# A change to a kernel

A Trainium2 kernel in raw Bass. Each change is traced through the code before it is run; then its result is given, and at the end why.

## The inputs

From the reference program:

~~~python
kernel_name = 'mk_adj_preln_d2_adj_128_7fbbe4'
~~~

The reference program's inputs, by name, type and shape:

~~~text
x: float32 [16, 1024, 128]
adj: float32 [16, 1024, 1024]
nodemask: int32 [16, 1024]
L0_gnn_W0: float32 [128, 128]
L0_gnn_b0: float32 [128]
L0_gnn_W1: float32 [128, 128]
L0_gnn_b1: float32 [128]
L0_gnn_W2: float32 [128, 128]
L0_gnn_b2: float32 [128]
L1_gnn_Wr1: float32 [128, 128]
L1_gnn_Wx1: float32 [128, 128]
L1_gnn_b1: float32 [128]
L1_gnn_g1: float32 [128]
L1_gnn_be1: float32 [128]
L1_gnn_Wr2: float32 [128, 128]
L1_gnn_Wx2: float32 [128, 128]
L1_gnn_b2: float32 [128]
L1_gnn_g2: float32 [128]
L1_gnn_be2: float32 [128]
L1_gnn_Wr3: float32 [128, 128]
L1_gnn_Wx3: float32 [128, 128]
L1_gnn_b3: float32 [128]
L1_gnn_g3: float32 [128]
L1_gnn_be3: float32 [128]
L1_gnn_Wl: float32 [384, 128]
L1_gnn_bl: float32 [128]
~~~

## The kernel

This version passes the check below. Parts that the changes do not touch are left out, as marked.

~~~python
from contextlib import ExitStack
import numpy as np
import concourse.bass as bass
from concourse import mybir
F32 = mybir.dt.float32
F32R = mybir.dt.float32r
F16 = mybir.dt.float16
BF16 = mybir.dt.bfloat16
FP8 = mybir.dt.float8e4
U8 = mybir.dt.uint8
I32 = mybir.dt.int32
ALU = mybir.AluOpType
# ... lines 13 to 15 left out
N = 1024
D = 128
NK = 8
BANK = 76
MAGIC = 8388608.0
ONE8 = 56.0
ROUNDS = [2, 3, 4, 6, 6, 3, 3, 8]
Q = 4
QUADS = G // Q
PAIRS = True
EW = 4
PACE = 22
AHEAD = 26
MID = 1
SQ = 1
# ... lines 31 to 36 stand in the diff
AGING = 200000
UNITS = [(2 * (u // 6) + u % 2, u % 6 // 2) for u in range(3 * G)]
ORDER = [G - 2, G - 1] + list(range(G - 2))
def bc(ap, n):
    return ap.unsqueeze(2).to_broadcast([ap.shape[0], ap.shape[1], n])
def blk(k):
    return slice(k * 128, k * 128 + 128)
def half(j):
    return slice(j * 512, j * 512 + 512)
def flat2(t):
    return t[:].rearrange("p k d -> p (k d)")
def over_rows(row):
    return row.unsqueeze(1).to_broadcast([128, NK, 128])
class Scope:
    def __init__(self, nc, ctx, name, bank=None):
        self.nc, self.ctx, self.name, self.bank, self.taken = nc, ctx, name, bank, 0
    def sb(self, name, shape, dt=F32):
        return self.ctx.enter_context(self.nc.sbuf_tensor(f"{self.name}_{name}", shape, dt))
    def ps(self, name, shape, dt=F32):
        return self.ctx.enter_context(self.nc.psum_tensor(f"{self.name}_{name}", shape, dt))
    def sems(self, names):
        names = names.split()
        if self.bank is None:
            return {n: self.ctx.enter_context(self.nc.semaphore(f"{self.name}_{n}")) for n in names}
        first, self.taken = self.taken, self.taken + len(names)
        assert self.taken <= len(self.bank)
        return dict(zip(names, self.bank[first:]))
# ... lines 64 to 78 left out
def build(nc, A):
    with ExitStack() as top:
        def sb(name, shape, dt=F32):
            return top.enter_context(nc.sbuf_tensor(name, shape, dt))
        C = {}
        C["ident"] = sb("ident", [128, 128])
        C["ident8"] = sb("ident8", [128, 128], FP8)
# ... lines 86 to 88 left out
        C["steps"] = sb("steps", [128, 2, NK, 6], BF16)
# ... lines 90 to 93 left out
        C["flag"] = sb("flag", [1, 1], I32)
        S = {}
        for n in ("x1", "z1", "z2", "ag1", "ag2"):
            S[n] = nc.dram_tensor(f"scr_{n}", [G, 128, N], F32, kind="Internal").ap()
        S["keep"] = nc.dram_tensor("scr_keep", [G, NK, 128, N], U8, kind="Internal").ap()
        C["bank"] = [[top.enter_context(nc.semaphore(f"bank{b}_{i}")) for i in range(BANK)] for b in range(2)]
        C["h0"], C["xt"] = sb("h0", [128, NK, 128]), sb("xt", [128, NK, 128])
        C["stage"] = sb("stage", [128, 5, 512])
# ... lines 102 to 125 left out
def setup(nc, A, C):
    with ExitStack() as ctx:
        P = Scope(nc, ctx, "s", C["bank"][1])
        S = P.sems("mask ident low upper mine fills sums sel")
        mi = P.sb("mi", [128, 128], I32)
        t = P.sb("t", [128, 2, 128])
        def sp(e):
# ... lines 133 to 147 left out
        def dve(e):
# ... lines 149 to 172 left out
            e.tensor_copy(C["ident8"][:], C["ident"][:], saturate=False)
            e.wait_ge(S["low"], 1)
# ... lines 175 to 183 left out
        self.engine, self.name, self.cost, self.rank = engine, name, cost, rank
        self.after, self.takes, self.frees, self.end = after, takes, frees, None
class Planner:
    def __init__(self):
        self.steps, self.chains = {}, {}
    def add(self, engine, name, cost, rank, after=(), chain=None, takes=None, frees=None):
        after = list(after)
        if chain:
            if chain in self.chains:
                after.append(self.chains[chain])
            self.chains[chain] = (engine,) + name
        self.steps[(engine,) + name] = Step(engine, name, cost, rank, after, takes, frees)
    def transfer(self, name, cost, after=(), chain=None, takes=None, frees=None, rank=3):
        self.add("sp", name, 70, rank, after, chain, takes)
        self.add("dma", name, cost, 0, [("sp",) + name], None, None, frees)
    def order(self, rings):
        steps = self.steps
        todo = {key: len(s.after) for key, s in steps.items()}
        users = {key: [] for key in steps}
        for key, s in steps.items():
# ... lines 204 to 209 stand in the diff
            ready = max((steps[a].end + (SIGNAL if a[0] != s.engine else -TAIL[a[0]]) for a in s.after), default=0)
            waiting[s.engine].append((ready, s))
        def start(ready, s):
            t = max(ready, clock[s.engine])
            if s.takes:
                at = free[s.takes][taken[s.takes] % len(free[s.takes])]
                t = None if at is None else max(t, at + SIGNAL)
            return t
        for s in steps.values():
            if not s.after:
                offer(s)
        for _ in range(len(steps)):
            best = None
            for e in ENGINES:
                for ready, s in waiting[e]:
                    t = start(ready, s)
                    if t is None:
                        continue
                    rank = s.rank - (t - ready) / AGING
                    if best is None or (t, ENGINES.index(e), rank, ready) < best[:4]:
                        best = (t, ENGINES.index(e), rank, ready, s)
            t, s = best[0], best[4]
            e = s.engine
# ... lines 233 to 238 stand in the diff
            clock[e] = t + s.cost
# ... lines 240 to 257 stand in the diff
    bank = []
    def post(u, after):
        add("pe", ("posta", u), 880, 0, after + bank + [("act", "evac", u, 1)])
        add("dve", ("postb", u), 1134, 1, [("pe", "posta", u), ("dma", "xload", UNITS[u][0])])
        transfer(("postb", u), 1400, [("dve", "postb", u)])
        bank[:] = [("dve", "postb", u)]
    def prepare(v):
        g, i = UNITS[v]
        soon, mid = ([("pe", "agg", 16 * (v - 1) + n)] if v else [] for n in (0, MID))
        if v > 1 and UNITS[v - 2][1] == 2:
            post(v - 2, soon)
        if i == 0:
            if g > 1:
                transfer(("lnload", g), 1400, [("pe", "hf", v - 1)], rank=1)
# ... lines 272 to 297 left out
    def agg(idx):
# ... lines 299 to 325 left out
    for idx in range(0, total, 2):
        for n in (idx + 2, idx + 3):
            if n < total:
                cos(n)
            if not PAIRS:
                agg(n - 2)
        if PAIRS:
            agg(idx)
            agg(idx + 1)
def plan_dilation(P):
    add, transfer = P.add, P.transfer
    total = 2 * NK * 3 * G
    fills, rows = [], []
    for n in sorted(range(QUADS * NK), key=lambda n: (n // NK // 2 * NK + n % NK, n // NK % 2)):
        quad, k = divmod(n, NK)
        p, K, prev = quad % 2, ROUNDS[k], block_before(n)
        place = (quad // 2 * (NK + GAP) + k + 0.5 * p) / PACE
# ... lines 343 to 366 stand in the diff
        for r in range(K):
            add("pe", ("rank", n, r), 260, 1, [("dve", "drop", n, r - 1)] if r else ready, None, "D0")
            add("dve", ("rule", n, r), 1290, 3, [("pe", "rank", n, r)] + ([] if r else [("dve", "base", n)] + done))
            add("act", ("rank", n, r), 1365, 1, [("dve", "rule", n, r)], None, None, "D0")
            add("dve", ("drop", n, r), 610, 3, [("act", "rank", n, r)] + ([] if r else [("dve", "cross", n)]))
        add("dve", ("bias", n), 700, 3, [("dve", "rule", n, K - 1)])
        add("dve", ("check", n), 610, 6, [("dve", "drop", n, K - 1)])
        for i in range(Q):
            for j in range(2):
# ... lines 376 to 391 stand in the diff
    plan_dilation(P)
    add = P.add
    add("dve", ("tally", 0), 200, 3, [("dve", "check", n) for n in range(QUADS * NK)])
    add("pe", ("tally", 1), 200, 2, [("dve", "tally", 0)], None, "D1")
    add("dve", ("tally", 1), 200, 3, [("pe", "tally", 1)], None, None, "D1")
# ... lines 397 to 409 stand in the diff
        hT = P.sb("hT", [128, N])
        Hr = [P.sb(f"Hr{i}", [128, NK, 128]) for i in range(2)]
        nh = [P.sb(f"nh{i}", [128, N], F32R) for i in range(2)]
        nl = [P.sb(f"nl{i}", [128, N], F32R) for i in range(2)]
        tmp = C["h0"]
        ew = [P.sb(f"ew{i}", [128, 512]) for i in range(EW)]
        acc = [P.ps(f"acc{i}", [128, 512]) for i in range(2)]
        cos = [P.ps(f"cos{i}", [128, 512]) for i in range(2)]
        pp = P.ps("pp", [128, NK, 128])
# ... lines 419 to 426 stand in the diff
        Au = P.sb("Au", [128, Q, 128], FP8)
        X = [P.sb(f"X{p}", [128, Q, 128], FP8) for p in range(2)]
        Sd = [[P.sb(f"Sd{p}{j}", [128, Q, 128], FP8) for j in range(2)] for p in range(2)]
        vr = [P.sb(f"vr{p}", [128, Q, 128], F16) for p in range(2)]
        base = [P.sb(f"base{p}", [128, Q, 6]) for p in range(2)]
        cnt = [P.sb(f"cnt{p}", [128, Q]) for p in range(2)]
        wb, own = [P.sb(f"wb{p}", [128, Q, 4]) for p in range(2)], P.sb("own", [128, Q])
        v = [P.sb(f"v{i}", [128, 512], F16) for i in range(3)]
        kp = [P.sb(f"kp{i}", [128, 512], FP8) for i in range(3)]
        small = P.sb("small", [128, 2, 9, Q])
# ... lines 437 to 445 stand in the diff
            for kind, *a in steps:
# ... lines 447 to 469 stand in the diff
            e.dma_start(rows[:], A["rows"][0:3, :].partition_broadcast(128)).then_inc(E["w"], 16)
            for kind, *a in plan["sp"]:
                if kind == "adjload":
                    g, k = a
                    if g > 1:
                        e.wait_ge(E["ew"], 16 * (6 * (g // 2 - 1) + 4 + g % 2) + 2 * k + 2)
                    e.dma_start(adj[g % 2][:, k, :], A["adjT"][g, blk(k), :]).then_inc(E[f"adj{g % 2}{k}"], 16)
                elif kind == "lnload":
                    g, = a
                    e.wait_ge(E["tnh"], 6 * (g // 2) + g % 2)
                    e.dma_start(flat2(tmp), A["x"][g]).then_inc(E["xl"], 16)
                elif kind == "xfirst":
                    e.dma_start(flat2(xt), A["x"][a[0]]).then_inc(E["xld"], 16)
                elif kind == "xload":
# ... lines 484 to 488 left out
                        if g == G - 1:
                            e.wait_ge(E["lnr"], G + 1)
                    e.dma_start(flat2(xt), A["x"][g]).then_inc(E["xld"], 16)
                elif kind == "postb":
                    g = UNITS[a[0]][0]
# ... lines 494 to 505 stand in the diff
                    if r > 2:
                        e.wait_ge(T["sign"], nth[("act", "row") + of["sp", "row"][r - 3]])
                    e.dma_start(af[r % 3], A["adj"][n // NK * Q + i, blk(n % NK), half(j)]).then_inc(
# ... lines 509 to 523 stand in the diff
                        C["kpload"], 16)
            e.wait_ge(E["xs"], 16 * (G - 1))
            for c in range(3):
# ... lines 527 to 538 stand in the diff
                    t = e.transpose(pp[:, k, :], src(k), C["ident"][:])
                t.then_inc(done, 1)
            def block_ready(n):
# ... lines 542 to 548 stand in the diff
                    if kind == "base":
                        e.wait_ge(T["b0"], nth["dve", "base", a[0]])
                    elif kind == "rank":
# ... lines 552 to 559 stand in the diff
            users = {"D0": [], "D1": []}
            for step in plan["pe"]:
                kind, *a = step
                if kind == "lnc":
                    g, = a
# ... lines 565 to 592 left out
                elif kind == "cos":
# ... lines 594 to 601 left out
                    e.matmul(cos[j][:], n[:, blk(k)], m[:, half(j)], start=False, stop=False)
                    e.matmul(cos[j][:], m[:, blk(k)], n[:, half(j)], start=False, stop=True).then_inc(E["cos"], 1)
                elif kind == "agg":
# ... lines 605 to 609 left out
                    e.matmul(acc[j][:], Hr[u % 2][:, k, :], ew[idx % EW][:], start=(k == 0),
                             stop=(k == NK - 1)).then_inc(E["agg"], 1)
                elif kind == "base":
                    n, = a
                    k = n % NK
                    block_ready(n)
# ... lines 616 to 624 stand in the diff
                elif kind == "rank":
                    n, r = a
                    p = n // NK % 2
                    if r:
                        e.wait_ge(T["sd"], nth["dve", "drop", n, r - 1])
                    else:
# ... lines 631 to 637 stand in the diff
                    n, i, j = a
                    k, K, p = n % NK, ROUNDS[n % NK], n // NK % 2
                    e.wait_ge(T["sd"], nth["dve", "drop", n, K - 1])
                    take("D1", step)
# ... lines 642 to 661 stand in the diff
                    e.matmul(D1[0:1, 0, 0:1], tot[:], C["ones1"][:], start=True, stop=True).then_inc(T["tot"], 1)
        def act(e):
            for kind, *a in plan["act"]:
                if kind == "lna":
                    g, = a
                    e.wait_ge(E["bag"], NK * (g + 1))
                    e.activation(lnsd[:], lnmv[:, :, 1], ACT.Sqrt, bias=C["eps"][:, 0:1]).then_inc(E["lnsd"], 1)
# ... lines 669 to 694 left out
                elif kind == "evac":
                    u, j = a
                    e.wait_ge(E["agg"], 16 * u + 15 + j)
                    if u and UNITS[u - 1][1] == 2:
                        e.wait_ge(E["tpost"], UNITS[u - 1][0] + 1)
                    e.activation(hT[:, half(j)], acc[j][:],
                                 ACT.Relu if UNITS[u][1] < 2 else ACT.Copy).then_inc(E["ev"], 1)
                elif kind == "row":
                    n, i, j = a
                    r, prev = nth["sp", "row", n, i, j] - 1, block_before(n)
# ... lines 705 to 711 stand in the diff
                    p = n // NK % 2
                    e.wait_ge(T["ru"], 10 * nth["dve", "rule", n, r])
                    for i in range(Q):
                        e.activation(vr[p][:, i, :], D0[:, i, :], ACT.Abs, bias=sm[p]["b2"][:, i:i + 1],
                                     scale=sm[p]["sc"][:, i:i + 1]).then_inc(T["vr"], 1)
                elif kind == "wide":
                    n, i, j = a
                    p, c = n // NK % 2, nth["act", "wide", n, i, j] - 1
                    e.wait_ge(T["wd"], nth["pe", "wide", n, i, j])
                    e.wait_ge(T["wb"], 4 * nth["dve", "bias", n])
# ... lines 722 to 729 stand in the diff
            for step in plan["dve"]:
                kind, *a = step
                if kind == "lna":
                    g, = a
                    x = xt if g in (1, G) else tmp
# ... lines 735 to 759 left out
                elif kind == "hb":
# ... lines 761 to 764 left out
                    if u > 1:
                        e.wait_ge(E["agg"], 16 * (u - 2) + 16)
# ... lines 767 to 777 left out
                elif kind == "ho":
                    u, = a
                    e.wait_ge(E["nh"], u + 1)
                    e.tensor_tensor(nl[u % 2][:], flat2(pp), nh[u % 2][:].bitcast(F32), ALU.subtract).then_inc(E["nl"], 1)
                elif kind == "cos":
# ... lines 783 to 788 left out
                    e.tensor_tensor(ew[idx % EW][:], adj[g % 2][:, k, half(j)], cos[j][:], ALU.mult).then_inc(E["ew"], 1)
                elif kind == "postb":
                    g = UNITS[a[0]][0]
                    e.wait_ge(E["tpost"], g + 1)
                    e.wait_ge(E["xld"], 16 * (g + 2))
                    e.tensor_tensor(xt[:], pp[:], xt[:], ALU.add).then_inc(E["xadd"], 1)
                elif kind == "low":
# ... lines 796 to 821 stand in the diff
                    e.tensor_reduce(tot[:], C["flags"][:], AXX, ALU.add).then_inc(T["sum"], 1)
                elif kind == "tally":
                    e.wait_ge(T["tot"], 1)
                    e.tensor_copy(C["flag"][:], D1[0:1, 0, 0:1]).then_inc(T["flag"], 1)
                elif kind == "base":
                    n, = a
                    prev = block_before(n)
                    e.wait_ge(T["bs"], nth["pe", "base", n])
                    if prev is not None:
                        e.wait_ge(T["wb"], 4 * nth["dve", "bias", prev])
                    e.tensor_copy(base[n // NK % 2][:].rearrange("p i c -> p (i c)"), D1[:, 0, 0:6 * Q]).then_inc(T["b0"], 1)
                elif kind == "rule":
                    n, r = a
                    quad, k = divmod(n, NK)
                    p, t0, prev = quad % 2, 10 * nth["dve", "rule", n, r] - 10, block_before(n)
                    mv, m, c = mv4[:, quad * Q:quad * Q + Q, k], sm[p], cnt[p]
                    if r == 0:
                        e.wait_ge(T["b0"], nth["dve", "base", n])
                        if prev is not None:
                            e.wait_ge(T["rw"], wides(prev))
                    e.wait_ge(T["ct"], nth["pe", "rank", n, r])
                    e.scalar_tensor_tensor(c[:], D0[:, :, 127], 0.5, base[p][:, :, 1], ALU.mult, ALU.add).then_inc(T["ru"], 1)
                    e.wait_ge(T["ru"], t0 + 1)
                    e.tensor_scalar(m["t"], c[:], 0.5, 0.5, ALU.add, ALU.mult).then_inc(T["ru"], 1)
                    e.scalar_tensor_tensor(m["g"], c[:], 10.5, mv, ALU.is_gt, ALU.mult).then_inc(T["ru"], 1)
                    e.wait_ge(T["ru"], t0 + 2)
                    e.tensor_scalar(m["sf"], m["t"], MAGIC, MAGIC, ALU.add, ALU.subtract).then_inc(T["ru"], 1)
                    e.scalar_tensor_tensor(m["va"], c[:], 1.5, mv, ALU.is_gt, ALU.mult).then_inc(T["ru"], 1)
                    e.wait_ge(T["ru"], t0 + 4)
                    e.reciprocal(m["iv"], m["sf"]).then_inc(T["ru"], 1)
# ... lines 852 to 859 left out
                elif kind == "drop":
# ... lines 861 to 865 left out
                    e.scalar_tensor_tensor(Sd[p][(r + 1) % 2][:], vr[p][:], 1.0, X[p][:], ALU.is_equal, ALU.is_lt,
                                           saturate=False).then_inc(T["sd"], 1)
                elif kind == "bias":
                    n, = a
                    k, p, t0 = n % NK, n // NK % 2, 4 * nth["dve", "bias", n] - 4
                    suffix, done = k // 2 + 1, t0 + 2
                    e.wait_ge(T["ru"], 10 * nth["dve", "rule", n, ROUNDS[k] - 1])
                    e.tensor_tensor(own[:], cnt[p][:], base[p][:, :, 1], ALU.subtract).then_inc(T["wb"], 1)
                    if suffix < 4:
                        e.wait_ge(T["wb"], t0 + 1)
                        e.scalar_tensor_tensor(base[p][:, :, 2 + suffix:6], bc(own[:], 4 - suffix), 2.0,
                                               base[p][:, :, 2 + suffix:6], ALU.mult, ALU.add).then_inc(T["wb"], 1)
                    else:
                        done = t0 + 1
                    e.wait_ge(T["wb"], done)
                    e.tensor_tensor(wb[p][:], base[p][:, :, 2:6], bc(sm[p]["sc"], 4), ALU.mult).then_inc(
                        T["wb"], t0 + 3 - done)
                    e.wait_ge(T["wb"], t0 + 3)
                    e.tensor_tensor(wb[p][:], wb[p][:], bc(sm[p]["h"], 4), ALU.add).then_inc(T["wb"], 1)
                elif kind == "check":
                    n, = a
                    p, c = n // NK % 2, nth["dve", "check", n]
                    e.wait_ge(T["sd"], nth["dve", "drop", n, ROUNDS[n % NK] - 1])
                    e.wait_ge(T["x"], earlier("dve", "cross", step))
                    if c > 1:
                        e.wait_ge(T["v8"], c - 1)
                    e.scalar_tensor_tensor(Au[:], Sd[p][0][:], 1.0, Sd[p][1][:], ALU.mult, ALU.not_equal,
                                           accum_out=C["flags"][:, n:n + 1], saturate=False).then_inc(T["v8"], 1)
                elif kind == "wide":
# ... lines 895 to 914 stand in the diff
        P = Scope(nc, ctx, "g", C["bank"][1])
        E = P.sems("load at sign low x rank rule vr sd wd av b1 row tr kp")
        mi, mf, mv = P.sb("mi", [128, NK], I32), P.sb("mf", [128, NK]), P.sb("mv", [128, NK])
        AT, R = P.sb("AT", [128, NK, N], FP8), P.sb("R", [128, NK, N], FP8)
        ats, af = P.sb("ats", [128, NK, 128]), P.sb("af", [128, N])
        Ab, Au, X = P.sb("Ab", [128, N], FP8), P.sb("Au", [128, 128], FP8), P.sb("X", [128, 128], FP8)
        Sd, kp = P.sb("Sd", [128, 128], FP8), P.sb("kp", [128, N], FP8)
        base, cnt, b1 = P.sb("base", [128, 2]), P.sb("cnt", [128, 1]), P.sb("b1", [128, 1])
        vr, v = P.sb("vr", [128, 128], F16), P.sb("v", [128, N], F16)
        sm = {n: P.sb(f"sm_{n}", [128, 1]) for n in ("t", "sf", "sc", "va", "h", "b", "c", "b2")}
        Dp = P.ps("D", [128, 2, 512])
        def stage(pe=None, act=None, dve=None, pool=None, sp=None):
            run(nc, pe, act, dve, pool, sp)
# ... lines 928 to 930 left out
        def rule(e, k, t0):
# ... lines 932 to 935 left out
            e.scalar_tensor_tensor(sm["sc"][:], cnt[:], 10.5, m, ALU.is_gt, ALU.mult).then_inc(E["rule"], 1)
            e.scalar_tensor_tensor(sm["va"][:], cnt[:], 1.5, m, ALU.is_gt, ALU.mult).then_inc(E["rule"], 1)
            e.wait_ge(E["rule"], t0 + 4)
            e.tensor_scalar(sm["sf"][:], sm["t"][:], MAGIC, MAGIC, ALU.add, ALU.subtract).then_inc(E["rule"], 1)
# ... lines 940 to 945 left out
        def removed(e):
            e.wait_ge(E["vr"], 1)
            e.scalar_tensor_tensor(Sd[:], vr[:], sm["sf"][:, 0:1], X[:], ALU.is_equal, ALU.is_lt,
                                   saturate=False).then_inc(E["sd"], 1)
# ... lines 950 to 955 left out
        with nc.Fori(0, G) as g:
            def graph(t):
                return t[bass.ds(g, 1)]
            def prepare(k):
                def sp(e):
# ... lines 961 to 976 left out
                        e.tensor_copy(mf[:], mi[:]).then_inc(E["low"], 1)
# ... lines 978 to 980 left out
            def start(k):
# ... lines 982 to 993 left out
                def dve(e):
                    if k:
                        e.tensor_tensor(AT[:, 0:k, blk(k)], AT[:, 0:k, blk(k)], R[:, 0:k, blk(k)], ALU.is_gt,
                                        saturate=False)
                    e.scalar_tensor_tensor(Au[:], Ab[:, blk(k)], 0.0, C["tri"][:], ALU.max, ALU.mult,
                                           saturate=False).then_inc(E["low"], 1)
                    e.wait_ge(E["low"], 1)
                    e.scalar_tensor_tensor(X[:], AT[:, k, blk(k)], 2.0, Au[:], ALU.mult, ALU.subtract,
                                           saturate=False).then_inc(E["x"], 1)
# ... lines 1003 to 1019 left out
            def wide(k):
# ... lines 1021 to 1043 left out
            def mask(q):
                def pe(e):
                    for j in range(2):
                        for b in range(4):
                            t = e.matmul(Dp[:, j, blk(b)], R[:, 4 * j + b, blk(q)], C["ident8"][:], start=True, stop=True)
                        t.then_inc(E["tr"], 1)
                def dve(e):
                    for j in range(2):
                        e.wait_ge(E["tr"], j + 1)
                        e.scalar_tensor_tensor(kp[:, half(j)], Dp[:, j, :], 0.5, R[:, q, half(j)], ALU.is_lt,
                                               ALU.is_gt, saturate=False).then_inc(E["kp"], 1)
                def sp(e):
                    e.wait_ge(E["kp"], 2)
                    e.dma_start(graph(S["keep"])[:, q].rearrange("o p n -> (o p) n"),
                                kp[:].bitcast(U8)).then_inc(E["load"], 16)
                    e.wait_ge(E["load"], 16)
                stage(pe=pe, dve=dve, sp=sp)
# ... lines 1061 to 1068 left out
        def sp(e):
            e.dma_start(C["kp0"].bitcast(U8), S["keep"][ORDER[0]].rearrange("k p n -> p k n")).then_inc(E["load"], 16)
            e.wait_ge(E["load"], 16)
        stage(sp=sp)
def adj_rows(A, g):
    return A["adjT"][g].rearrange("(k p) n -> p k n", p=128)
def fold(P, C, stats, l, pv):
    E = P.sems("f_ag f_sd f_rs f_s f_ms f_t f_tb f_pv f_row f_w")
    ag, sd, rs, ms = P.sb(f"ag{l}", [128, 2]), P.sb(f"bsd{l}", [128, 1]), P.sb(f"brs{l}", [128, 1]), P.sb(f"bms{l}", [128, 1])
# ... lines 1078 to 1103 left out
def layer1_middle(nc, A, C, S):
    with ExitStack() as ctx:
        P, P2 = Scope(nc, ctx, "b", C["bank"][1]), Scope(nc, ctx, "c2", C["bank"][0])
# ... lines 1107 to 1120 left out
        kp = [C["kp0"], P.sb("kp1", [128, NK, N], FP8)[:],
# ... lines 1122 to 1141 left out
        def slot(p):
# ... lines 1143 to 1145 left out
        def sp(e):
# ... lines 1147 to 1214 left out
        def pe(e):
            def agg(n, src, use, j, blocks=range(NK)):
# ... lines 1217 to 1294 left out
            last, early = (G - 1, z[(G - 1) % 2], use_z(G - 1)), 6
# ... lines 1296 to 1550 left out
def layer1_last(nc, A, C, S):
    with ExitStack() as ctx:
        P = Scope(nc, ctx, "c3", C["bank"][1])
# ... lines 1554 to 1570 left out
        p1, p2, py, pt = (P.ps(n, [128, NK, 128]) for n in ("p1", "p2", "py", "pt"))
# ... lines 1572 to 1582 left out
        def sp(e):
# ... lines 1584 to 1763 left out
            def add(g, k, src):
                return e.scalar_tensor_tensor(part[g][:, k, :], src[:, k, :], C["mf2"][:, g * NK + k:g * NK + k + 1],
                                              part[g][:, k, :], ALU.mult, ALU.add)
# ... lines 1767 to 1858 left out
~~~

## The check

Each version is built for the chip and then run in the instruction-level simulator with its race detector on. The run must end, and the outputs must be finite and agree with the reference within bounds. A version can fail by a data race, a semaphore race, a deadlock, NaN or inf, wrong values, a read of memory that it has not written, or a refusal by the build. The simulator fills memory that was never written with NaN and refuses most reads of bytes that still belong to an earlier tile.

## Change 1, to the kernel above

~~~diff
--- before.py
+++ after.py
@@ -31,6 +31,7 @@
 GAP = 0.2
 FIRST = 10
 RANKS = 3 * NK + 2
+FLIPS = [(0, 0), (1, 0), (2, 0), (3, 0), (0, 1), (1, 1), (2, 1), (3, 1)]
 ENGINES = ("pe", "act", "dve", "pool", "sp", "dma")
 TAIL = {"pe": 60, "act": 130, "dve": 90, "pool": 150, "sp": 0, "dma": 2000}
 SIGNAL = 100
@@ -204,6 +205,7 @@
             for a in s.after:
                 users[a].append(key)
         taken, held = {r: 0 for r in rings}, {}
+        self.turns = {r: {} for r in rings}
         free = {r: [0] * n for r, n in rings.items()}
         clock, waiting, out = ({e: z() for e in ENGINES} for z in (int, list, list))
         def offer(s):
@@ -233,6 +235,7 @@
             waiting[e] = [w for w in waiting[e] if w[1] is not s]
             if s.takes:
                 slot = taken[s.takes] % len(free[s.takes])
+                self.turns[s.takes][s.name[1:]] = taken[s.takes]
                 taken[s.takes] += 1
                 free[s.takes][slot] = None
                 held[(s.takes,) + s.name] = slot
@@ -240,18 +243,23 @@
             s.begin, s.end = t, clock[e] + TAIL[e]
             out[e].append(s.name)
             if s.frees:
-                free[s.frees][held[(s.frees,) + s.name]] = s.end
+                ring, key = (s.frees, s.name) if s.frees in rings else (s.frees[0], s.frees)
+                free[ring][held[(ring,) + key]] = s.end
             for key in users[(e,) + s.name]:
                 todo[key] -= 1
                 if todo[key] == 0:
                     offer(steps[key])
         return out
+def graphs_of(quad):
+    return [(ORDER[0] + i) % Q for i in range(Q)]
+def masker(quad, q, j):
+    late = max(q | 1, 4 * j + 3) == NK - 1
+    return "dve" if quad > 1 and late and q % 2 else "pool"
+def readers(quad, i, k):
+    seen = [(q, k // 4) for q in range(NK)] + [(k, 1 - k // 4)]
+    return [(masker(quad, q, j), "mask", quad, i, q, j) for q, j in seen]
 def block_before(n):
     return n - 1 if n % NK else n - NK - 1 if n >= 2 * NK else None
-def bank_of(quad, i, q, j):
-    return "D0" if quad > 1 and j and q % 2 else "D1"
-def masks_of(k):
-    return [(q, k // 4) for q in range(NK)] + [(k, 1 - k // 4)]
 def plan_units(P):
     add, transfer = P.add, P.transfer
     total = 2 * NK * 3 * G
@@ -343,24 +351,21 @@
         begin = max(0, int(FIRST + (total - FIRST) * place))
         gate = [("pe", "agg", begin)] if n else []
         early = [("pe", "agg", begin - AHEAD)] if begin > AHEAD else []
-        soon = [("pe", "agg", begin - 8)] if begin > 8 else []
         done = [("dve", "wide", prev, i, j) for i in range(Q) for j in range(2)] if prev is not None else []
         for i in range(Q):
-            freed = [("dve", "mask", quad - 2, i, q, j) for q, j in masks_of(k)] if quad > 1 else []
-            for h in range(2):
-                transfer(("fill", quad, k, i, h), 700, early + freed, None, f"ats{h}")
-                add("pool", ("fill", quad, k, i, h), 2000, 1, [("dma", "fill", quad, k, i, h)], None, None, f"ats{h}")
+            freed = readers(quad - 2, i, k) if quad > 1 else []
             for j in range(2):
-                transfer(("row", n, i, j), 700, soon + ([("dve", "wide", prev, i, j)] if done else []),
+                transfer(("row", n, i, j), 700, early + ([("dve", "wide", prev, i, j)] if done else []),
                          None, "af")
-                add("act", ("row", n, i, j), 520, 2, [("dma", "row", n, i, j)], None, None, "af")
-        filled = [("pool", "fill", quad, k, i, h) for i in range(Q) for h in range(2)]
+                add("act", ("row", n, i, j), 620, 2, [("dma", "row", n, i, j)], None, None, "af")
+            transfer(("fill", n, i), 800, freed + [("act", "row", n, i, j) for j in range(2)])
+        filled = [("dma", "fill", n, i) for i in range(Q)]
         ready = gate + (filled if k == 0 else [("dve", "low", n, i) for i in range(Q)])
         if k:
             for i in range(Q):
-                add("dve", ("low", n, i), 75 + 133 * k, 5, gate + filled[2 * i:2 * i + 2] +
+                add("dve", ("low", n, i), 75 + 133 * k + 90 * (k > 1 and k % 2), 5, gate + filled +
                     [("dve", "wide", n - 1, i, j) for j in range(2)])
-        add("dve", ("cross", n), 1330, 5, ready + [("act", "row", n, i, k // 4) for i in range(Q)] + filled +
+        add("dve", ("cross", n), 1330, 5, ready + filled +
             ([("dve", "check", prev)] if done else []))
         add("pe", ("base", n), 700, 1, ready, None, "D1")
         add("dve", ("base", n), 190, 2, [("pe", "base", n)], None, None, "D1")
@@ -376,16 +381,17 @@
                 add("pe", ("wide", n, i, j), 330, 1, [("dve", "drop", n, K - 1)], None, "D1")
                 add("act", ("wide", n, i, j), 900, 1, [("pe", "wide", n, i, j), ("dve", "bias", n)], None, "v", "D1")
                 add("dve", ("wide", n, i, j), 605, 4, [("act", "wide", n, i, j)], None, None, "v")
-        for j in range(2):
-            for q in range(NK):
-                for i in range(Q):
-                    if k == max(q, 4 * j + 3):
-                        add("pe", ("mask", quad, i, q, j), 260, 2 + j * (1 + q) / 16,
-                            [("dve", "wide", quad * NK + b, i, c) for b, c in
-                             [(b, q // 4) for b in range(4 * j, 4 * j + 4)] + [(q, j)]], None, bank_of(quad, i, q, j))
-                        add("dve", ("mask", quad, i, q, j), 600, 3, [("pe", "mask", quad, i, q, j)], None, "kp",
-                            bank_of(quad, i, q, j))
-                        transfer(("mask", quad, i, q, j), 250, [("dve", "mask", quad, i, q, j)], None, None, "kp")
+        for m, j in FLIPS:
+            if k == max(2 * m + 1, 4 * j + 3):
+                for i in graphs_of(quad):
+                    transfer(("flip", quad, i, m, j), 600, [("dve", "wide", quad * NK + b, i, m // 2)
+                             for b in range(4 * j, 4 * j + 4)], "flip", "flip", rank=2)
+                    for q in (2 * m, 2 * m + 1):
+                        last = ("flip", quad, i, m, j) if q % 2 else None
+                        e = masker(quad, q, j)
+                        add(e, ("mask", quad, i, q, j), 1150 if e == "pool" else 700, 1, [("dma", "flip", quad, i, m, j),
+                            ("dve", "wide", quad * NK + q, i, j)], f"flip{quad}{i}{m}{j}", "kp", last)
+                        transfer(("mask", quad, i, q, j), 300, [(e, "mask", quad, i, q, j)], None, None, "kp")
 def layer0_plan():
     P = Planner()
     plan_units(P)
@@ -397,13 +403,13 @@
     quad, i = divmod(ORDER[0], Q)
     P.transfer(("keep", 0), 2800, [("dma", "mask", quad, i, q, j) for q in range(NK) for j in range(2)] +
                [("act", "row", n, i, j) for n in range(NK * QUADS) for i in range(Q) for j in range(2)])
-    return P.order({"D0": 1, "D1": 1, "ats0": 1, "ats1": 1, "af": 3, "v": 3, "kp": 3})
+    return P.order({"D0": 1, "D1": 1, "af": 3, "v": 3, "kp": 3, "flip": 4}), P.turns["kp"]
 def layer0(nc, A, C, S):
     with ExitStack() as ctx:
         P = Scope(nc, ctx, "a", C["bank"][0])
         E = P.sems("w xl xld xs tln relu ph hr sq cl nrm rn vn tnh nh nl cos ew agg ev tpost xadd "
                    "bst bag lnsd lnrs lnr " + " ".join(f"adj{i}{k}" for i in range(2) for k in range(NK)))
-        T = P.sems("ats0 ats1 at af0 af1 af2 sign low au x bs b0 ct ru vr sd v8 wb wd av rw tr kp kps0 kps1 kps2 sum tot flag")
+        T = P.sems("at0 at1 fl0 fl1 fl2 fl3 af0 af1 af2 sign low au x bs b0 ct ru vr sd v8 wb wd av rw kpd kpp kps0 kps1 kps2 sum tot flag")
         W, rows = P.sb("W", [128, 3, 128]), P.sb("rows", [128, 3, 128])
         adj = C["adj"]
         xt = C["xt"]
@@ -419,8 +425,9 @@
         lnst, lnmv = P.sb("lnst", [128, NK, 6]), P.sb("lnmv", [128, NK, 2])
         lnsd, lnrs = P.sb("lnsd", [128, NK]), P.sb("lnrs", [128, NK])
         ss, s2, s3, rn = (P.sb(n, [128, NK]) for n in ("rnss", "rns2", "rns3", "rnrn"))
-        TT = P.sb("T", [128, 2 * Q, NK, N], FP8)
-        ats = [C["stage"][:, i, :].rearrange("p (q n) -> p q n", q=4) for i in range(2)]
+        TT = P.sb("T", [128, 2 * Q, NK // 2, NK, 128, 2], FP8)
+        flip = [C["stage"][:, i // 2, 256 * (i % 2):256 * (i % 2) + 256].bitcast(F16).rearrange("p (b x) -> p b x", b=4)
+                for i in range(4)]
         af = [C["stage"][:, 2 + i, :] for i in range(3)]
         tot = P.sb("tot", [128, 1])
         Ab = P.sb("Ab", [128, 2 * Q, N], FP8)
@@ -437,9 +444,8 @@
         sm = [{n: small[:, p, x, :] for x, n in enumerate(("t", "sf", "iv", "g", "sc", "va", "h", "c", "b2"))}
               for p in range(2)]
         D0, D1 = P.ps("D0", [128, Q, 128]), P.ps("D1", [128, Q, 128])
-        D = {"D0": D0, "D1": D1}
         mv4 = C["mv"][:].rearrange("p (g k) -> p g k", k=NK)
-        plan = layer0_plan()
+        plan, ring = layer0_plan()
         nth = {}
         for name, steps in plan.items():
             seen = {}
@@ -447,23 +453,45 @@
                 seen[kind] = seen.get(kind, 0) + 1
                 nth[(name, kind) + tuple(a)] = seen[kind]
         of = {(name, kind): [s[1:] for s in steps if s[0] == kind]
-              for name, steps in plan.items() for kind in ("rank", "wide", "mask", "row", "fill")}
+              for name, steps in plan.items() for kind in ("rank", "wide", "mask", "row", "flip")}
         def slots(n):
             first = Q * (n // NK % 2)
             return slice(first, first + Q)
         def wides(n):
             return max(nth["dve", "wide", n, i, j] for i in range(Q) for j in range(2))
-        def filled(n, h):
-            return max(nth["pool", "fill", n // NK, n % NK, i, h] for i in range(Q))
+        def at_blocks(slot, q, k):
+            return TT[:, slot, q // 2, k, :, q % 2]
+        def row_half(slot, j, k):
+            return TT[:, slot, 2 * j:2 * j + 2, k].rearrange("p m x s -> p m s x")
+        def in_pairs(half_row):
+            return half_row.rearrange("p (m x s) -> p m s x", m=2, s=2)
+        def as_blocks(half_row):
+            return half_row.rearrange("p (m s x) -> p m s x", m=2, s=2)
+        def wait_fills(e, n):
+            e.wait_ge(T[f"at{n // NK % 2}"], 16 * Q * (NK * (n // NK // 2) + n % NK + 1))
+        def wait_masks(e, masks):
+            for by, sem in (("dve", "kpd"), ("pool", "kpp")):
+                mine = [nth[m] for m in masks if m[0] == by]
+                if mine:
+                    e.wait_ge(T[sem], max(mine))
+        def users_of(quad, i, m, j):
+            return [(masker(quad, q, j), "mask", quad, i, q, j) for q in (2 * m, 2 * m + 1)]
+        every = [(masker(a[0], *a[2:]), "mask") + a for a in ring]
+        def mask(e, quad, i, q, j, done):
+            slot, c, r = Q * (quad % 2) + i, ring[quad, i, q, j], nth["sp", "flip", quad, i, q // 2, j] - 1
+            e.wait_ge(T[f"fl{r % 4}"], 16 * (r // 4 + 1))
+            e.wait_ge(T["rw"], nth["dve", "wide", quad * NK + q, i, j])
+            if c > 2:
+                e.wait_ge(T[f"kps{c % 3}"], 16 * (c // 3))
+            turned = flip[r % 4].bitcast(FP8).rearrange("p (m t) (x s) -> p m t x s", t=2, s=2)
+            e.tensor_tensor(as_blocks(kp[c % 3][:]), row_half(slot, j, q), turned[:, :, :, :, q % 2], ALU.mult,
+                            saturate=False).then_inc(T[done], 1)
         def earlier(engine, kind, upto):
             count = 0
             for s in plan[engine]:
                 if s == upto:
                     return count
                 count += s[0] == kind
-        def ring_fill(quad, k, i, h):
-            same = [f for f in of["sp", "fill"] if f[3] == h]
-            return same.index((quad, k, i, h)), same
         def sp(e):
             clear(e, C["bank"][1])
             e.dma_start(W[:], A["W"][:, 0:3, :]).then_inc(E["w"], 16)
@@ -494,12 +522,22 @@
                     e.wait_ge(E["xadd"], g + 1)
                     e.dma_start(S["x1"][g], flat2(xt)).then_inc(E["xs"] if g < G - 1 else C["xlast"], 16)
                 elif kind == "fill":
-                    quad, k, i, h = a
-                    r, same = ring_fill(quad, k, i, h)
-                    if r:
-                        e.wait_ge(T["at"], nth[("pool", "fill") + same[r - 1]])
-                    e.dma_start(ats[h], A["adjT"][quad * Q + i][half(h), blk(k)].rearrange(
-                        "(q p) n -> p q n", p=128)).then_inc(T[f"ats{h}"], 16)
+                    n, i = a
+                    quad, k = divmod(n, NK)
+                    slot = Q * (quad % 2) + i
+                    e.wait_ge(T["sign"], max(nth["act", "row", n, i, j] for j in range(2)))
+                    if quad > 1:
+                        wait_masks(e, readers(quad - 2, i, k))
+                    e.dma_start_transpose(TT[:, slot, :, k].rearrange("p m x s -> p m (x s)").bitcast(F16),
+                                          Ab[:, slot, :].bitcast(F16)).then_inc(T[f"at{quad % 2}"], 16)
+                elif kind == "flip":
+                    quad, i, m, j = a
+                    r = nth["sp", "flip", quad, i, m, j] - 1
+                    e.wait_ge(T["rw"], max(nth["dve", "wide", quad * NK + b, i, m // 2] for b in range(4 * j, 4 * j + 4)))
+                    if r > 3:
+                        wait_masks(e, users_of(*of["sp", "flip"][r - 4]))
+                    e.dma_start_transpose(flip[r % 4], TT[:, Q * (quad % 2) + i, m, 4 * j:4 * j + 4].rearrange(
+                        "p k x s -> p (k x s)").bitcast(F16)).then_inc(T[f"fl{r % 4}"], 16)
                 elif kind == "row":
                     n, i, j = a
                     r = nth["sp", "row", n, i, j] - 1
@@ -509,15 +547,15 @@
                         T[f"af{r % 3}"], 16)
                 elif kind == "mask":
                     quad, i, q, j = a
-                    c = nth["dve", "mask", quad, i, q, j] - 1
-                    e.wait_ge(T["kp"], c + 1)
+                    c = ring[quad, i, q, j]
+                    wait_masks(e, [(masker(quad, q, j), "mask", quad, i, q, j)])
                     e.dma_start(S["keep"][quad * Q + i, q][:, half(j)], kp[c % 3][:].bitcast(U8)).then_inc(
                         T[f"kps{c % 3}"], 16)
                 elif kind == "keep":
                     quad, i = divmod(ORDER[0], Q)
                     e.wait_ge(T["sign"], 2 * Q * QUADS * NK)
-                    e.wait_ge(T["at"], 2 * Q * QUADS * NK)
-                    stored = [nth["dve", "mask", quad, i, q, j] - 1 for q in range(NK) for j in range(2)]
+                    wait_masks(e, every)
+                    stored = [ring[quad, i, q, j] for q in range(NK) for j in range(2)]
                     for c in range(3):
                         e.wait_ge(T[f"kps{c}"], max(16 * (m // 3 + 1) for m in stored if m % 3 == c))
                     e.dma_start(C["kp0"].bitcast(U8), S["keep"][ORDER[0]].rearrange("k p n -> p k n")).then_inc(
@@ -527,12 +565,7 @@
                 e.wait_ge(T[f"kps{c}"], 16 * ((2 * G * NK + 2 - c) // 3))
         def pool(e):
             for kind, *a in plan["pool"]:
-                quad, k, i, h = a
-                e.wait_ge(T[f"ats{h}"], 16 * (ring_fill(quad, k, i, h)[0] + 1))
-                if quad > 1:
-                    e.wait_ge(T["kp"], max(nth["dve", "mask", quad - 2, i, q, j] for q, j in masks_of(k)))
-                e.tensor_scalar(TT[:, Q * (quad % 2) + i, 4 * h:4 * h + 4, blk(k)].bitcast(U8), ats[h], 0.0, ONE8,
-                                ALU.is_gt, ALU.mult).then_inc(T["at"], 1)
+                mask(e, *a, "kpp")
         def pe(e):
             def transposes(src, done):
                 for k in range(NK):
@@ -542,7 +575,7 @@
                 if n % NK:
                     e.wait_ge(T["low"], max(nth["dve", "low", n, i] for i in range(Q)))
                 else:
-                    e.wait_ge(T["at"], max(filled(n, 0), filled(n, 1)))
+                    wait_fills(e, n)
             def take(bank, step):
                 if users[bank]:
                     kind, *a = users[bank][-1]
@@ -552,8 +585,6 @@
                         e.wait_ge(T["vr"], Q * nth["act", "rank", a[0], a[1]])
                     elif kind == "wide":
                         e.wait_ge(T["av"], nth["act", "wide", a[0], a[1], a[2]])
-                    elif kind == "mask":
-                        e.wait_ge(T["kp"], nth["dve", "mask", a[0], a[1], a[2], a[3]])
                     else:
                         e.wait_ge(T["flag"], 1)
                 users[bank].append(step)
@@ -616,9 +647,8 @@
                     take("D1", step)
                     others = [q for q in range(NK) if q != k]
                     for i in range(Q):
-                        slab = TT[:, Q * (n // NK % 2) + i]
                         for q in others:
-                            t = e.matmul(D1[:, 0, 6 * i:6 * i + 6], slab[:, q, blk(k)],
+                            t = e.matmul(D1[:, 0, 6 * i:6 * i + 6], at_blocks(Q * (n // NK % 2) + i, q, k),
                                          C["steps"][:, 1 if q < k else 0, q, 0:6],
                                          start=(q == others[0]), stop=(q == others[-1]))
                     t.then_inc(T["bs"], 1)
@@ -631,7 +661,7 @@
                         block_ready(n)
                     take("D0", step)
                     for i in range(Q):
-                        t = e.matmul(D0[:, i, :], Sd[p][r % 2][:, i, :] if r else TT[:, Q * p + i, n % NK, blk(n % NK)],
+                        t = e.matmul(D0[:, i, :], Sd[p][r % 2][:, i, :] if r else at_blocks(Q * p + i, n % NK, n % NK),
                                      C["U2"][:, 0:128], start=True, stop=True)
                     t.then_inc(T["ct"], 1)
                 elif kind == "wide":
@@ -642,20 +672,10 @@
                     for q in range(4 * j, 4 * j + 4):
                         b, odd = q - 4 * j, q % 2
                         t = e.matmul(D1[:, b:b + 2 - odd, :],
-                                     Sd[p][K % 2][:, i, :] if q == k else TT[:, Q * p + i, q, blk(k)],
+                                     Sd[p][K % 2][:, i, :] if q == k else at_blocks(Q * p + i, q, k),
                                      C["UL"][:, 0:128 if odd else 256], start=(b == 0), stop=(b == 3),
                                      skip_group_check=True)
                     t.then_inc(T["wd"], 1)
-                elif kind == "mask":
-                    quad, i, q, j = a
-                    slab = TT[:, Q * (quad % 2) + i]
-                    e.wait_ge(T["rw"], max([nth["dve", "wide", quad * NK + b, i, q // 4] for b in range(4 * j, 4 * j + 4)]
-                                           + [nth["dve", "wide", quad * NK + q, i, j]]))
-                    bank = bank_of(quad, i, q, j)
-                    take(bank, step)
-                    for b in range(4):
-                        t = e.matmul(D[bank][:, b, :], slab[:, q, blk(4 * j + b)], C["ident8"][:], start=True, stop=True)
-                    t.then_inc(T["tr"], 1)
                 elif kind == "tally":
                     e.wait_ge(T["sum"], 1)
                     take("D1", step)
@@ -705,7 +725,7 @@
                     e.wait_ge(T[f"af{r % 3}"], 16 * (r // 3 + 1))
                     if prev is not None:
                         e.wait_ge(T["rw"], nth["dve", "wide", prev, i, j])
-                    e.activation(Ab[:, Q * (n // NK % 2) + i, half(j)], af[r % 3], ACT.Sign,
+                    e.activation(in_pairs(Ab[:, Q * (n // NK % 2) + i, half(j)]), as_blocks(af[r % 3]), ACT.Sign,
                                  saturate=False).then_inc(T["sign"], 1)
                 elif kind == "rank":
                     n, r = a
@@ -722,8 +742,8 @@
                     if c > 2:
                         e.wait_ge(T["rw"], nth[("dve", "wide") + of["act", "wide"][c - 3]])
                     for g in range(2):
-                        t = e.activation(v[c % 3][:, g * 256:g * 256 + 256], D1[:, 2 * g:2 * g + 2, :].rearrange(
-                            "p b c -> p (b c)"), ACT.Abs, bias=wb[p][:, i, 2 * j + g:2 * j + g + 1],
+                        t = e.activation(v[c % 3][:, g * 256:g * 256 + 256].rearrange("p (x s) -> p s x", s=2),
+                            D1[:, 2 * g:2 * g + 2, :], ACT.Abs, bias=wb[p][:, i, 2 * j + g:2 * j + g + 1],
                             scale=sm[p]["sc"][:, i:i + 1])
                     t.then_inc(T["av"], 1)
         def dve(e):
@@ -796,26 +816,33 @@
                     n, i = a
                     quad, k = divmod(n, NK)
                     slab = TT[:, Q * (quad % 2) + i]
-                    e.wait_ge(T["at"], max(nth["pool", "fill", quad, k, i, h] for h in range(2)))
+                    wait_fills(e, n)
                     e.wait_ge(T["rw"], max(nth["dve", "wide", n - 1, i, j] for j in range(2)))
-                    e.tensor_tensor(slab[:, 0:k, blk(k)], slab[:, 0:k, blk(k)],
-                                    slab[:, k, 0:128 * k].rearrange("p (q c) -> p q c", c=128), ALU.is_gt,
-                                    saturate=False).then_inc(T["low"], 1)
+                    pairs = k // 2
+                    kept = slab[:, k // 2, 0:k, :, k % 2]
+                    if pairs:
+                        into = slab[:, 0:pairs, k].rearrange("p m x s -> p m s x")
+                        t = e.tensor_tensor(into, into, kept[:, 0:2 * pairs].rearrange("p (m s) x -> p m s x", s=2),
+                                            ALU.mult, saturate=False)
+                    if k % 2:
+                        into = slab[:, pairs, k, :, 0]
+                        t = e.tensor_tensor(into, into, kept[:, k - 1], ALU.mult, saturate=False)
+                    t.then_inc(T["low"], 1)
                 elif kind == "cross":
                     n, = a
                     k, s, p = n % NK, slots(n), n // NK % 2
-                    e.wait_ge(T["at"], filled(n, k // 4))
-                    e.wait_ge(T["sign"], max(nth["act", "row", n, i, k // 4] for i in range(Q)))
+                    wait_fills(e, n)
                     checks, c = earlier("dve", "check", step), nth["dve", "cross", n]
                     if checks:
                         e.wait_ge(T["v8"], checks)
                     if c > 1:
                         e.wait_ge(T["x"], c - 1)
-                    e.scalar_tensor_tensor(Au[:], Ab[:, s, blk(k)], 0.0,
+                    mine = Ab[:, s, 256 * (k // 2):256 * (k // 2) + 256].rearrange("p i (x s) -> p i x s", s=2)
+                    e.scalar_tensor_tensor(Au[:], mine[:, :, :, k % 2], 0.0,
                                            C["tri"][:].unsqueeze(1).to_broadcast([128, Q, 128]), ALU.max, ALU.mult,
                                            saturate=False).then_inc(T["au"], 1)
                     e.wait_ge(T["au"], c)
-                    e.scalar_tensor_tensor(X[p][:], TT[:, s, k, blk(k)], 2.0, Au[:], ALU.mult, ALU.subtract,
+                    e.scalar_tensor_tensor(X[p][:], TT[:, s, k // 2, k, :, k % 2], 2.0, Au[:], ALU.mult, ALU.subtract,
                                            saturate=False).then_inc(T["x"], 1)
                 elif kind == "tally" and a[0] == 0:
                     e.wait_ge(T["v8"], QUADS * NK)
@@ -895,20 +922,12 @@
                     n, i, j = a
                     slot, k, c = Q * (n // NK % 2) + i, n % NK, nth["act", "wide", n, i, j] - 1
                     e.wait_ge(T["av"], c + 1)
-                    e.scalar_tensor_tensor(TT[:, slot, 4 * j:4 * j + 4, blk(k)],
-                                           v[c % 3][:].rearrange("p (q c) -> p q c", c=128), 1.0,
-                                           Ab[:, slot, half(j)].rearrange("p (q c) -> p q c", c=128),
-                                           ALU.not_equal, ALU.is_lt, saturate=False).then_inc(T["rw"], 1)
+                    e.scalar_tensor_tensor(TT[:, slot, 2 * j:2 * j + 2, k].rearrange("p m x s -> p m (x s)"),
+                                           v[c % 3][:].rearrange("p (m c) -> p m c", m=2), 1.0,
+                                           Ab[:, slot, half(j)].rearrange("p (m c) -> p m c", m=2),
+                                           ALU.not_equal, ALU.is_ge, saturate=False).then_inc(T["rw"], 1)
                 elif kind == "mask":
-                    quad, i, q, j = a
-                    c = nth["dve", "mask", quad, i, q, j] - 1
-                    if c > 2:
-                        e.wait_ge(T[f"kps{c % 3}"], 16 * (c // 3))
-                    e.wait_ge(T["tr"], nth["pe", "mask", quad, i, q, j])
-                    e.scalar_tensor_tensor(kp[c % 3][:].rearrange("p (q c) -> p q c", c=128),
-                                           D[bank_of(quad, i, q, j)][:], 0.5,
-                                           TT[:, Q * (quad % 2) + i, 4 * j:4 * j + 4, blk(q)],
-                                           ALU.is_lt, ALU.is_gt, saturate=False).then_inc(T["kp"], 1)
+                    mask(e, *a, "kpd")
         run(nc, pe, act, dve, pool, sp)
 def dilate_all(nc, A, C, S):
     with ExitStack() as ctx:
~~~

### Trace

1. Hunks in order.
 - `FLIPS` lists eight (m, j) pairs.
 - The planner records ring turns in `self.turns`, and `frees` may now be a tuple.
 - `graphs_of`, `masker` and `readers` replace `bank_of` and `masks_of`.
 - In the plan, a fill becomes a DMA transpose of Ab and waits on both rows. Masks become flip transposes (ring "flip", 4) plus products on Pool or DVE (ring "kp", 3).
 - `keep` keeps its plan edges.
 - Semaphores: `at0 at1 fl0..3 kpd kpp` come in; `ats0 ats1 at tr kp` go.
 - `TT` becomes [128, 2Q, 4, 8, 128, 2]; `flip` sits in `stage` rows 0 and 1.
 - SP: fill, flip, mask and keep waits are rewritten. Pool runs masks. PE loses its mask step and reads `at_blocks`.
 - ACT writes Ab and v in pair order. DVE `low`, `cross`, `wide` and `mask` follow the new layout.

2. Does the bank hold the semaphores? E has 27 + 16 = 43 names and T has 32. That makes 75 of `BANK = 76`.

3. Fill layout. Ab viewed as F16 has 512 columns, with index m·128+x holding the bytes for blocks 2m and 2m+1. The output is `TT[:, slot, :, k]`, [128, 4, 128] in F16. So TT[x, m, k, p, s] = A[128k+p, (2m+s)·128+x], which is the old slab at q = 2m+s. `at_blocks` indexes exactly that. Sign gives 0 or 1, as `ONE8` bytes did. The transpose is 2-byte, on SP, into SBUF, with 128 partitions; those meet conditions the Trainium skill sets on its DMA page. All transposes come from SP, so there is one stream.

4. Can `at{p}` be met by the wrong increments? `wait_fills` for n=0 asks 64, and for n=7 asks 512. Fills of n+1 follow rows of n+1, which follow `e.wait_ge(T["rw"], nth["dve", "wide", prev, i, j])`. DVE reached that wide only after `wait_fills(e, n)` in cross. No later fill can pad the count. The same chain orders the Ab overwrite behind the fill's read.

5. Polarity. `wide` now stores (v≠1) ≥ Ab, which is 1 unless removed. `low` multiplies by it where the old form was A > R. k=1 has pairs=0 and uses only the odd branch. k=2 has one pair. k=7 has three pairs plus block 6. The two products write different m, and neither reads bytes that the other writes. The v layout (x s) per 256 matches Ab's (m x s).

6. Flip and mask values. flip[p, b, x, s] is TT[x, m, 4j+b, p, s], and `turned[..., q % 2]` picks block q. The product with `row_half` is kept·kept, equal to the old (D<0.5)>TT. The output bytes are again 1.0 or 0 in block order.

7. Refill against old readers. Column k of a slot is read by flips with j = k//4 for every m, and by masks with q = k for both j. `readers` names all of those, and a mask waits for its flip. The refill race closes on `wait_masks(e, readers(quad - 2, i, k))`.

8. Flip ring. `held[(ring,) + key]` is ("flip", "flip", quad, i, m, j) on both sides. Reuse waits on both users, q=2m and 2m+1, four flips back. Only one flip per `fl` semaphore is in flight.

9. kp ring. Turn c uses slot c%3 and waits `kps{c % 3}` for 16·(c//3). A mask of turn c therefore needs the store of turn c−3, which SP issues in its plan order.

10. SP's `keep`. Code: `wait_masks(e, every)`, with `every` built from the whole ring, so it needs all masks of all graphs. Plan: `("dma", "mask", quad, i, q, j)` for the one graph `ORDER[0]`, plus all rows. Does the plan put `keep` after the other masks anyway? No edge says so, and SP is in order: stores and flips behind `keep` cannot issue until it passes.

11. Where does that graph fall? ORDER[0] = G−2. With G a multiple of Q, it is i=2 of the last quad. `graphs_of` gives 2, 3, 0, 1, so its flip is the first of each four. The flip chain ends with (3,1) for i = 2, 3, 0, 1. After i=2's q=7 mask come masks for i = 3, 0 and 1, two each.

12. Run the tail with the planner's costs. Start to slot free on Pool: 1150+150+100+70+100+300+2000+100 = 3970. On DVE: 700+90+100+70+100+300+2000+100 = 3460. With three slots and Pool/DVE alternating, the gaps P→D and D→P solve 2x+y=3970 and x+2y=3460, so x≈1493 and y≈983. The chain's minimum P→D gap of 1400 is kept.

13. Let D(i=2) be turn c, starting at 0. Then P(3)=c+1 starts at 983, D(3)=c+2 at 2476, P(0)=c+3 at 3460, D(0)=c+4, P(1)=c+5, D(1)=c+6. `keep` becomes ready at 3460, when the store of c completes. P(0) only starts then, since it needs that same slot. Its store reaches SP about 1400 later, behind `keep`.

14. At run time SP sits at `wait_masks(e, every)`. That needs turn c+6, which waits for the store of c+3, and that store is queued behind `keep` on SP. It is a cycle, independent of real speeds once the order is planned.

15. Could other DVE work change this? If P(3) starts before D(2), the last turn is c+5 and needs the store of c+2 planned before `keep`. That mask can start only when the store of c−1 is done, so it depends on spacing and may just fit. The constants on left-out lines (G) and the other SP work keep this from being exact.

16. Remaining places. PE's removed mask step takes its `tr` and `kp` waits with it. `take` no longer meets mask users, so the D0/D1 hand-over is whole. The final `kps` totals still count 2·G·NK stores. The Pool product reads SBUF only, and each core keeps to its own partitions.

17. Weighing: layout, polarity, refill and semaphore counts hold. The fault is `keep` waiting on masks its plan edges do not cover, while SP must still issue the stores that free their kp slots. The regular tail order closes that cycle, so a hang on SP is forecast. The spared case in step 15 leaves some room for a pass.

Verdict before the run: it deadlocks (chance of passing: 33 in 100).

### Result

The version deadlocked.

~~~text
DeadlockException: Deadlock detected!
simulate(): machine quiescent with 6 timeline(s) still parked — deadlock:
  Core 0: SP waits for DVE, DVE waits for SP.
  The program has branches, so an instruction said to be still to come may never run.
  Core 0: SP is stuck at I-23681 (EventSemaphore, just before kernel.py:561): bank0_67 (Sem167) is 39 and must be >= 40. DVE I-20724 (TensorTensor, kernel.py:487) would add 1, but DVE is stuck at it.
  Core 0: DVE is stuck at I-20724 (TensorTensor, kernel.py:487): bank0_69 (Sem169) is 1344 and must be >= 1360. SP I-23685 (DMACopy, kernel.py:552) would add 16, but comes 3 instructions after I-23681, where SP is stuck; 1 more instruction would add to it.
  Core 0: PL is stuck at I-23712 (EventSemaphore, just before kernel.py:110): barrier_Pool_Activation_PE_DVE_SP_gather (Sem96) is 2 and must be >= 4. SP I-23709 (Drain, just before kernel.py:110) would add 1, but comes 11 instructions after I-23681, where SP is stuck; 337 more instructions would add to it.
  Core 0: ACT is stuck at I-23704 (EventSemaphore, just before kernel.py:110): barrier_Pool_Activation_PE_DVE_SP_release (Sem97) is 0 and must be >= 1. PL I-23713 (EventSemaphore, just before kernel.py:110) would add 4, but comes 1 instruction after I-23712, where PL is stuck; 84 more instructions would add to it.
  ... the rest is left out
~~~

## Trying a fix

Steps 10 and 14 found it. `bank0_67` is `kpd`: `keep` wants the fortieth DVE mask through `every`. That mask, turn 255, wants `bank0_69`, `kps0`, at 1360, so turn 252's store, behind `keep`. The wait likely protects `flip` bytes in `stage`, so the plan needs its edges.

~~~diff
--- before.py
+++ after.py
@@ -403,5 +403,6 @@
     quad, i = divmod(ORDER[0], Q)
     P.transfer(("keep", 0), 2800, [("dma", "mask", quad, i, q, j) for q in range(NK) for j in range(2)] +
-               [("act", "row", n, i, j) for n in range(NK * QUADS) for i in range(Q) for j in range(2)])
+               [("act", "row", n, i, j) for n in range(NK * QUADS) for i in range(Q) for j in range(2)] +
+               [key for key in P.steps if key[:2] in (("pool", "mask"), ("dve", "mask"))])
     return P.order({"D0": 1, "D1": 1, "af": 3, "v": 3, "kp": 3, "flip": 4}), P.turns["kp"]
 def layer0(nc, A, C, S):
~~~

Every mask product now precedes `keep` in the plan, and a product is planned only once its kp slot is freed, so each store it needs is issued on SP before `keep`. Stores left behind `keep` free no slot that a mask still wants. No semaphore or buffer is added. The old run had reached the last mask; what remains is a race past that point, such as in the unseen use of `kp0`, or a wrong value. Chance of passing: 84 in 100.

The patched version passed the check.

The passing run confirms the cure: each mask product is planned before `keep`, so the stores that free their kp slots reach SP first. Nothing that `wait_masks(e, every)` allowed is given up. Narrowing that wait is the other place, but what it protects was a guess, since the lines that place `kp0` are left out. The patched version was not run on a chip.

## Why change 1 failed

A planned step's wait on an in-order queue, for work that nothing else places ahead of it, must be covered by plan edges or by ring turns, or the planner may put it ahead of work that it needs; the rule follows from `order` and from SP issuing in order. The earlier `keep` waited for fills, rows and its own graph's stores, never directly for all masks. On a chip the wait would also be unsatisfiable, and the Trainium skill's page on hangs lists such waits as a cause.

The trace in hindsight. The forecast was right, and by the real cause. Step 10 decided it, and steps 13 and 14 named the closing store: c+3 for the mask of turn c+6, which the message fits with c = 249. Recounted: 75 semaphores, 3970 and 3460, gaps 1493 and 983 all hold. Step 16 is loose on `tr`, which PE's mask step incremented and the DVE mask waited on. Steps 11 to 13 rested on G and the plan times, which the left-out lines keep from being exact; the 40 DVE masks and turn 255 fit G = 16. Step 15's doubt is settled: the tail order did close the cycle.

To carry over. When a planned instruction gets a wider wait, check that its plan edges or ring turns cover everything the wait needs; on an in-order queue, a store behind it may be what frees the ring slot for the awaited work.
